# Reordering of work around the main edge loop: index staging on ScalarE, and the carry-cap transpose, fix-up indices and sortedness flag moved behind the loop on TensorE and VectorE

A Trainium2 kernel in raw Bass, reviewed for correctness before it was run.

## The reference

~~~python
import numpy as np
import jax
import jax.numpy as jnp
def _softmax(x, axis=-1):
    return jax.nn.softmax(x, axis=axis)
def _gelu(x):
    return jax.nn.gelu(x, approximate=True)
def _silu(x):
    return jax.nn.silu(x)
def _sigmoid(x):
    return jax.nn.sigmoid(x)
def _layernorm(x, axis=-1, eps=1e-05):
    m = jnp.mean(x, axis=axis, keepdims=True)
    v = jnp.var(x, axis=axis, keepdims=True)
    return (x - m) / jnp.sqrt(v + eps)
def _scatter_add(tgt, idx, src, axis=0):
    return tgt.at[idx].add(src)
def _segment_sum(src, seg, n):
    return jax.ops.segment_sum(src, seg, n)
kernel_name = 'mk_gnn_resnorm_d1_gnn_r8_04a72b'
def setup_inputs(seed: int=0):
    np.random.seed(seed)
    _w = jnp.asarray
    def _rec_inputs():
        import jax
        import jax.numpy as jnp
        _gk = jax.random.key(seed)
        x = -0.0008691 + 1 * jax.random.normal(jax.random.fold_in(_gk, 1), (6250, 128), jnp.float32)
        _s = jax.random.randint(jax.random.fold_in(_gk, 2), (100000,), 0, 6250, jnp.int32)
        _d = jax.random.randint(jax.random.fold_in(_gk, 3), (100000,), 0, 6250, jnp.int32)
        _loop = jnp.arange(6250, dtype=jnp.int32)
        src = jnp.concatenate([_s, _d, _loop])
        dst = jnp.concatenate([_d, _s, _loop])
        _o = jnp.argsort(dst, stable=True)
        src = src[_o]
        dst = dst[_o]
        return (x, src, dst)
    x, src, dst = _rec_inputs()
    def _L0_gnn_setup():
        import jax, jax.numpy as jnp
        import numpy as np
        N_NODES = 1250
        N_EDGES = 80000
        IN_CH = 128
        OUT_CH = 128
        key = jax.random.key(seed)
        k1, k2, k3, k4 = jax.random.split(key, 4)
        x = jax.random.normal(k1, (N_NODES, IN_CH), dtype=jnp.float32)
        edge_index = jax.random.randint(k2, (2, N_EDGES), 0, N_NODES, dtype=jnp.int64)
        bound = 1.0 / np.sqrt(2 * IN_CH)
        W = jax.random.uniform(k3, (OUT_CH, 2 * IN_CH), dtype=jnp.float32, minval=-bound, maxval=bound)
        b = jax.random.uniform(k4, (OUT_CH,), dtype=jnp.float32, minval=-bound, maxval=bound)
        return {'x': x, 'W': W, 'b': b, 'edge_index': edge_index}
    _L0_gnn_all = _L0_gnn_setup()
    _L0_gnn_in = {k: v for k, v in _L0_gnn_all.items() if k in ('W', 'b')}
    del _L0_gnn_all
    return {'x': x, 'src': src, 'dst': dst, 'L0_gnn_W': _L0_gnn_in['W'], 'L0_gnn_b': _L0_gnn_in['b']}
def reference(x, src, dst, L0_gnn_W, L0_gnn_b):
    import jax
    import jax.numpy as jnp
    def _L0_gnn_ref(x, W, b, edge_index):
        import jax, jax.numpy as jnp
        import numpy as np
        N_NODES = 1250
        N_EDGES = 80000
        IN_CH = 128
        OUT_CH = 128
        src, dst = (edge_index[0], edge_index[1])
        x_i = x[dst]
        x_j = x[src]
        feat = jnp.concatenate([x_i, x_j - x_i], axis=-1)
        msg = feat @ W.T + b
        out = jax.ops.segment_max(msg, dst, num_segments=x.shape[0])
        return jnp.where(jnp.isfinite(out), out, 0.0)
    edge_index = jnp.stack([src, dst])
    x = _layernorm(x + _L0_gnn_ref(x, L0_gnn_W, L0_gnn_b, edge_index), axis=-1)
    return x
_drawn_inputs = setup_inputs
def setup_inputs(seed=0):
    import zlib
    import numpy as np
    out = dict(_drawn_inputs(seed))
    spreads = {}
    factors = {}
    for name, (base, spread) in spreads.items():
        noise = np.random.default_rng([zlib.crc32(name.encode()), seed]).standard_normal(out[name].shape)
        drawn = base * np.exp(spread * noise) if base else spread * noise
        out[name] = jnp.asarray(drawn.astype(out[name].dtype))
    for name, factor in factors.items():
        out[name] = (out[name] * factor).astype(out[name].dtype)
    return out
~~~

## The kernel before

This version passed the check below.

~~~python
from contextlib import ExitStack
import concourse.bass as bass
from concourse import mybir
P = 128
F32 = mybir.dt.float32
BF16 = mybir.dt.bfloat16
I32 = mybir.dt.int32
I16 = mybir.dt.int16
ALU = mybir.AluOpType
ACT = mybir.ActivationFunctionType
AX_X = mybir.AxisListType.X
F32_MAX = 3.4028234663852886e38
ROUND = 12582912.0
FAR = float(1 << 20)
EPS = 1e-5
def largest_divisor(n, most):
    return max(d for d in range(1, most + 1) if n % d == 0)
def build(nc, x, src, dst, W, b, out):
    N, D = x.shape
    E, = src.shape
    HI = largest_divisor(N, P - 1)
    LO = N // HI
    EDGE_COLS = -(-E // P)
    LAST_COLS = E - (P - 1) * EDGE_COLS
    U = largest_divisor(EDGE_COLS // 2, 16)
    GU = U - 1
    BLOCKS = EDGE_COLS // U
    PAIRS = BLOCKS // 2
    PICKED = BLOCKS - 2
    assert PAIRS * 2 * U == EDGE_COLS and 0 < LAST_COLS <= EDGE_COLS and D == P
    HISTORY_ROWS = P * EDGE_COLS
    LOWEST_ROW = HISTORY_ROWS
    SPARE_ROW = HISTORY_ROWS + 1
    GROUP = 4
    GROUPS = -(-LO // GROUP)
    CHUNK_GROUPS = [0, 2, 5, 8, 11, GROUPS]
    CHUNKS = len(CHUNK_GROUPS) - 1
    CHUNK_LO = [min(g * GROUP, LO) for g in CHUNK_GROUPS]
    HOTS = 5
    HOT_LO = LO // HOTS
    HALF = P // 2
    WARM_UP = 24
    TAIL = 4
    HI_SPLIT = [(0, HI // 16 * 16), (HI // 16 * 16, HI)]
    EDGE_SPLIT = [(0, 112), (112, P - 1)]
    EDGE_LOADS = 2 * len(EDGE_SPLIT) + 5
    table = nc.dram_tensor("table", [N, D], F32, kind="Internal").ap()
    history = nc.dram_tensor("history", [SPARE_ROW + P, D], F32, kind="Internal").ap()
    history_cols = history[0:HISTORY_ROWS, :].rearrange("(p k) d -> p (k d)", p=P)
    x_rows = x.rearrange("(h l) d -> h (l d)", l=LO)
    table_rows = table.rearrange("(h l) d -> h (l d)", l=LO)
    out_rows = out.rearrange("(h l) d -> h (l d)", l=LO)
    with ExitStack() as ctx:
        def sb(name, shape, dt=F32):
            return ctx.enter_context(nc.sbuf_tensor(name, shape, dt))
        def ps(name, shape):
            return ctx.enter_context(nc.psum_tensor(name, shape, F32))
        def sem(name):
            return ctx.enter_context(nc.semaphore(name))
        x_sb = sb("x_sb", [P, LO, D])
        parts01 = x_sb[:, :, :].rearrange("p l d -> p (l d)").bitcast(BF16).rearrange(
            "p (s l d) -> p s l d", s=2, d=D)
        part2 = sb("part2", [P, LO, D], BF16)
        parts = [parts01[:, 0], parts01[:, 1], part2[:, :, :]]
        xT = sb("xT", [P, LO, HI])
        M = sb("M", [P, LO, D])
        w_sb = sb("w_sb", [P, 2 * D])
        w_diff = sb("w_diff", [P, D])
        w2T = sb("w2T", [P, D])
        wdT = sb("wdT", [P, D])
        b_row = sb("b_row", [1, GROUP * D])
        one_row = sb("one_row", [1, P])
        lowest = sb("lowest", [1, D])
        ident = sb("ident", [P, P])
        before = sb("before", [P, P])
        digit_i = sb("digit_i", [P, P], I32)
        digit = sb("digit", [P, P], BF16)
        zeros = sb("zeros", [P, P], BF16)
        eps = sb("eps", [P, 1])
        node_i = sb("node_i", [P, LO], I32)
        node = sb("node", [P, LO, HALF], I16)
        src_sb = sb("src_sb", [P, EDGE_COLS], I32)
        dst_f = sb("dst_f", [P, EDGE_COLS + 2])
        dst_i = dst_f[:, :].bitcast(I32)
        change = sb("change", [P, EDGE_COLS + 1])
        work = sb("work", [P, EDGE_COLS])
        col_i = work[:, :].bitcast(I32)
        hi_bf = sb("hi_bf", [P, EDGE_COLS], BF16)
        lo_bf = sb("lo_bf", [P, EDGE_COLS], BF16)
        stage = [sb(f"stage{i}", [P, U], I32) for i in range(2)]
        rows = [sb(f"rows{i}", [P, U, D]) for i in range(2)]
        running = [sb(f"running{i}", [P, U, D]) for i in range(2)]
        hot_hi = [sb(f"hot_hi{i}", [P, U, HI], BF16) for i in range(2)]
        hot_lo = [sb(f"hot_lo{i}", [P, U, LO], BF16) for i in range(2)]
        src_wide = sb("src_wide", [P, P])
        src_row = [sb(f"src_row{i}", [P, P], I16) for i in range(2)]
        hot_src = sb("hot_src", [P, 2, LO, P], BF16)
        slow_B = M[:, :, :].rearrange("p l d -> p (l d)")[:, 0:N]
        slow_max = hot_src[:, :, :, :].rearrange("p s l e -> p (s l e)").bitcast(F32)[:, 0:N]
        SLOW_HI = [(h, min(h + 512 // LO, HI)) for h in range(0, HI, 512 // LO)]
        size = rows[0][:, 0:2 * GROUP, :].rearrange("p (s u) d -> p s (u d)", s=2)
        finite = rows[1][:, :, :].rearrange("p u d -> p (u d)").bitcast(I32)
        y = running[0][:, :, :].rearrange("p u d -> p (u d)")
        count = sb("count", [P, LO])
        upto = sb("upto", [P, LO])
        rowsum = sb("rowsum", [P, 1])
        offset = sb("offset", [P, 1])
        end_idx = sb("end_idx", [P, LO], I32)
        nonempty = sb("nonempty", [P, LO])
        ones_lo = sb("ones_lo", [P, LO])
        flags = sb("flags", [P, 2])
        caps = sb("caps", [P, 2])
        full_bc = sb("full_bc", [P, P])
        full_capT = sb("full_capT", [P, P])
        first_end = sb("first_end", [P, 1])
        has_end = sb("has_end", [P, 1])
        falls = sb("falls", [P, 1])
        ones_col = sb("ones_col", [P, 1])
        unsorted_i = sb("unsorted_i", [1, 1], I32)
        base_i = sb("base_i", [P, 2], I32)
        base_f = sb("base_f", [P, 2])
        fix_from = sb("fix_from", [P, 1])
        fix_to = sb("fix_to", [P, 1])
        fix_from_i = sb("fix_from_i", [P, 1], I32)
        fix_to_i = sb("fix_to_i", [P, 1], I32)
        fix_rows = sb("fix_rows", [P, D])
        fixed = sb("fixed", [P, D])
        carryT = sb("carryT", [P, P + 1])
        stats = sb("stats", [P, LO, 6])
        mean_var = sb("mean_var", [P, LO, 2])
        std = sb("std", [P, LO])
        rstd = sb("rstd", [P, LO])
        shift = sb("shift", [P, LO])
        p_xT = [ps(f"p_xT{i}", [P, 512]) for i in range(2)]
        p_picked = p_xT
        p_B = [ps(f"p_B{i}", [P, 512]) for i in range(2)]
        p_A = p_B
        p_w = ps("p_w", [P, 512])
        p_src = p_w
        p_count = ps("p_count", [P, 512])
        p_small = ps("p_small", [P, 512])
        p_carry = ps("p_carry", [P, 512])
        s_const = sem("s_const")
        s_x = [sem(f"s_x{c}") for c in range(CHUNKS)]
        s_x_again = [sem(f"s_x_again{c}") for c in range(CHUNKS)]
        s_w = sem("s_w")
        s_edges_clear = sem("s_edges_clear")
        s_edges = sem("s_edges")
        s_node_i = sem("s_node_i")
        s_node = sem("s_node")
        s_dst = sem("s_dst")
        s_change = sem("s_change")
        s_zeros = sem("s_zeros")
        s_wdiff = sem("s_wdiff")
        s_order = sem("s_order")
        s_porder = sem("s_porder")
        s_unsorted = sem("s_unsorted")
        s_slow_pB = sem("s_slow_pB")
        s_slow_B = sem("s_slow_B")
        s_slow_edges = sem("s_slow_edges")
        s_slow_turned = sem("s_slow_turned")
        s_slow_rows = sem("s_slow_rows")
        s_slow_out = sem("s_slow_out")
        s_pw = sem("s_pw")
        s_wT = sem("s_wT")
        s_pxT = sem("s_pxT")
        s_xT = sem("s_xT")
        s_pB = sem("s_pB")
        s_B = sem("s_B")
        s_part = [sem(f"s_part{i}") for i in range(3)]
        s_rest = [sem(f"s_rest{i}") for i in range(2)]
        s_pA = sem("s_pA")
        s_A = sem("s_A")
        s_table = [sem(f"s_table{c}") for c in range(CHUNKS)]
        s_dve = sem("s_dve")
        s_lowest = sem("s_lowest")
        s_lowest_out = sem("s_lowest_out")
        s_fullbc = sem("s_fullbc")
        s_pfull = sem("s_pfull")
        s_staged = sem("s_staged")
        s_go = sem("s_go")
        s_rows = [sem(f"s_rows{i}") for i in range(2)]
        s_rows_tail = [sem(f"s_rows_tail{i}") for i in range(-(-GU // TAIL))]
        s_steps = sem("s_steps")
        s_hot = sem("s_hot")
        s_counted = sem("s_counted")
        s_wide = sem("s_wide")
        s_psrc = sem("s_psrc")
        s_src_row = sem("s_src_row")
        s_hot_src = sem("s_hot_src")
        s_picked = sem("s_picked")
        s_history = [sem(f"s_history{i}") for i in range(2)]
        s_rowsum = sem("s_rowsum")
        s_poffset = sem("s_poffset")
        s_ends = sem("s_ends")
        s_fix_read = sem("s_fix_read")
        s_pT = sem("s_pT")
        s_carryT = sem("s_carryT")
        s_pcarry = sem("s_pcarry")
        s_fixed = sem("s_fixed")
        s_fix_written = sem("s_fix_written")
        s_max = [sem(f"s_max{g}") for g in range(GROUPS)]
        s_sum = sem("s_sum")
        s_y = sem("s_y")
        s_size = sem("s_size")
        s_finite = sem("s_finite")
        s_var = sem("s_var")
        s_std = sem("s_std")
        s_shift = sem("s_shift")
        s_normed = sem("s_normed")
        s_out = sem("s_out")
        block = ctx.enter_context(nc.Block())
        LAST = (BLOCKS - 1) % 2
        def group_lo(g):
            return g * GROUP, min((g + 1) * GROUP, LO)
        def chunk_of(g):
            return max(c for c in range(CHUNKS) if CHUNK_GROUPS[c] <= g)
        @block.sync
        def _(sp):
            sp.dma_start(w_sb[:, :], W).then_inc(s_w, 16)
            def load_x(c, done):
                for h0, h1 in HI_SPLIT:
                    sp.dma_start(x_sb[h0:h1, CHUNK_LO[c]:CHUNK_LO[c + 1], :],
                                 x_rows[h0:h1, CHUNK_LO[c] * D:CHUNK_LO[c + 1] * D]).then_inc(done, 16)
            for c in range(CHUNKS):
                load_x(c, s_x[c])
            sp.wait_ge(s_edges_clear, 3)
            dst_main = dst[0:(P - 1) * EDGE_COLS].rearrange("(p k) -> p k", k=EDGE_COLS)
            dst_next = dst[EDGE_COLS:EDGE_COLS * P - EDGE_COLS].rearrange("(p k) -> p k", k=EDGE_COLS)
            for p0, p1 in EDGE_SPLIT:
                sp.dma_start(dst_i[p0:p1, 1:EDGE_COLS + 1], dst_main[p0:p1, :]).then_inc(s_edges, 16)
            sp.dma_start(dst_i[P - 1:P, 1:LAST_COLS + 1],
                         dst[(P - 1) * EDGE_COLS:E].rearrange("(a k) -> a k", a=1)).then_inc(s_edges, 16)
            sp.dma_start(dst_i[1:P, 0:1], dst_main[0:P - 1, EDGE_COLS - 1:EDGE_COLS],
                         allow_slow_non_contiguous=True).then_inc(s_edges, 16)
            sp.dma_start(dst_i[0:P - 2, EDGE_COLS + 1:EDGE_COLS + 2], dst_next[:, 0:1],
                         allow_slow_non_contiguous=True).then_inc(s_edges, 16)
            sp.dma_start(dst_i[P - 2:P - 1, EDGE_COLS + 1:EDGE_COLS + 2],
                         dst[(P - 1) * EDGE_COLS:(P - 1) * EDGE_COLS + 1].rearrange("(a k) -> a k", a=1)
                         ).then_inc(s_edges, 16)
            src_main = src[0:(P - 1) * EDGE_COLS].rearrange("(p k) -> p k", k=EDGE_COLS)
            for p0, p1 in EDGE_SPLIT:
                sp.dma_start(src_sb[p0:p1, :], src_main[p0:p1, :]).then_inc(s_edges, 16)
            sp.dma_start(src_sb[P - 1:P, 0:LAST_COLS],
                         src[(P - 1) * EDGE_COLS:E].rearrange("(a k) -> a k", a=1)).then_inc(s_edges, 16)
            for c in range(CHUNKS):
                sp.wait_ge(s_B, CHUNK_GROUPS[c + 1])
                for h0, h1 in HI_SPLIT:
                    sp.dma_start(table_rows[h0:h1, CHUNK_LO[c] * D:CHUNK_LO[c + 1] * D],
                                 M[h0:h1, CHUNK_LO[c]:CHUNK_LO[c + 1], :]).then_inc(s_table[c], 16)
            for k in range(GROUP):
                sp.dma_start(b_row[0:1, k * D:(k + 1) * D], b.rearrange("(a d) -> a d", a=1)).then_inc(s_w, 16)
            sp.wait_ge(s_lowest, 1)
            sp.dma_start(history[LOWEST_ROW:LOWEST_ROW + 1, :], lowest[0:1, :]).then_inc(s_lowest_out, 16)
            def write_history(j, par, u0=0, u1=U):
                sp.wait_ge(s_steps, j * U + u1)
                sp.dma_start(history_cols[:, bass.ds(j * (U * D) + u0 * D, (u1 - u0) * D)],
                             running[par][:, u0:u1, :].rearrange("p u d -> p (u d)")
                             ).then_inc(s_history[par], 16)
            with sp.Fori(0, PAIRS - 1) as i:
                for par in range(2):
                    write_history(i * 2 + par, par)
            write_history(BLOCKS - 2, 0)
            write_history(BLOCKS - 1, 1, 0, 2 * TAIL)
            write_history(BLOCKS - 1, 1, 2 * TAIL, U)
            sp.wait_ge(s_picked, PICKED)
            sp.wait_ge(s_fix_read, 16)
            for c in range(CHUNKS):
                load_x(c, s_x_again[c])
            for g in range(GROUPS):
                l0, l1 = group_lo(g)
                sp.wait_ge(s_normed, l1)
                for h0, h1 in HI_SPLIT:
                    sp.dma_start(out_rows[h0:h1, l0 * D:l1 * D], M[h0:h1, l0:l1, :]).then_inc(s_out, 16)
            sp.wait_ge(s_out, 16 * len(HI_SPLIT) * GROUPS)
        @block.gpsimd
        def _(pool):
            pool.memset(ident[:, :], 0.0).then_inc(s_const, 1)
            pool.memset(before[:, :], 0.0).then_inc(s_const, 1)
            pool.memset(dst_i[:, LAST_COLS + 1:EDGE_COLS + 2], N).then_inc(s_edges_clear, 1)
            pool.memset(dst_i[:, 0:1], -1).then_inc(s_edges_clear, 1)
            pool.memset(src_sb[:, LAST_COLS:EDGE_COLS], 0).then_inc(s_edges_clear, 1)
            pool.wait_ge(s_const, 2)
            pool.affine_select(out=ident[:, :], in_=ident[:, :], compare_op=ALU.not_equal, fill=1.0,
                               base=0, pattern=[[-1, P]], channel_multiplier=1).then_inc(s_const, 1)
            pool.affine_select(out=before[:, :], in_=before[:, :], compare_op=ALU.is_ge, fill=1.0,
                               base=0, pattern=[[-1, P]], channel_multiplier=1).then_inc(s_const, 1)
            pool.iota(digit_i[:, :], pattern=[[1, P]], base=0, channel_multiplier=0).then_inc(s_const, 1)
            pool.iota(col_i, pattern=[[1, EDGE_COLS]], base=0, channel_multiplier=0).then_inc(s_const, 1)
            pool.iota(base_i[:, 0:1], pattern=[[0, 1]], base=0, channel_multiplier=EDGE_COLS).then_inc(s_const, 1)
            pool.iota(base_i[:, 1:2], pattern=[[0, 1]], base=SPARE_ROW, channel_multiplier=1
                      ).then_inc(s_const, 1)
            pool.iota(node_i[:, :], pattern=[[1, LO]], base=0, channel_multiplier=LO).then_inc(s_node_i, 1)
            pool.wait_ge(s_node_i, 1)
            pool.tensor_copy(node[:, :, :], node_i[:, :].unsqueeze(2).to_broadcast([P, LO, HALF])
                             ).then_inc(s_node, 1)
            pool.wait_ge(s_edges, 16 * EDGE_LOADS)
            pool.tensor_copy(dst_f[:, :], dst_i[:, :]).then_inc(s_dst, 1)
            for c in range(CHUNKS):
                pool.wait_ge(s_table[c], 16 * len(HI_SPLIT))
            def gather_row(par, u, landed):
                pool.indirect_dma_start(
                    out=rows[par][:, u, :], out_offset=None, in_=table[:, :],
                    in_offset=bass.IndirectOffsetOnAxis(ap=stage[par][:, u:u + 1], axis=0),
                ).then_inc(landed, 16)
            def clear_to_gather(j):
                pool.wait_ge(s_staged, j + 1)
                pool.wait_ge(s_steps, (j - 1) * U)
                pool.sem_inc(s_go, 1)
            for par in range(2):
                pool.wait_ge(s_staged, par + 1)
                for u in range(U):
                    gather_row(par, u, s_rows[par])
            with pool.Fori(1, PAIRS - 1) as i:
                for par in range(2):
                    clear_to_gather(i * 2 + par)
                    for u in range(GU):
                        gather_row(par, u, s_rows[par])
            clear_to_gather(BLOCKS - 2)
            for u in range(GU):
                gather_row(0, u, s_rows[0])
            clear_to_gather(BLOCKS - 1)
            for u in range(GU):
                gather_row(1, u, s_rows_tail[u // TAIL])
            for par in range(2):
                pool.wait_ge(s_history[par], 16 * (PAIRS + par))
            pool.wait_ge(s_lowest_out, 16)
            pool.indirect_dma_start(
                out=fix_rows[:, :], out_offset=None, in_=history[0:HISTORY_ROWS, :],
                in_offset=bass.IndirectOffsetOnAxis(ap=fix_from_i[:, 0:1], axis=0)).then_inc(s_fix_read, 16)
            pool.wait_ge(s_fixed, 1)
            pool.indirect_dma_start(
                out=history[:, :], out_offset=bass.IndirectOffsetOnAxis(ap=fix_to_i[:, 0:1], axis=0),
                in_=fixed[:, :], in_offset=None).then_inc(s_fix_written, 16)
            pool.wait_ge(s_fix_written, 16)
            pool.wait_ge(s_ends, 1)
            unsorted = pool.value_load(unsorted_i[0:1, 0:1], min_val=0, max_val=1)
            with pool.If(unsorted > 0):
                pool.wait_ge(s_slow_rows, GROUPS + 1)
                for h0, h1 in HI_SPLIT:
                    pool.dma_start(history[0:N, :].rearrange("(h l) d -> h (l d)", l=LO)[h0:h1, :],
                                   M[h0:h1, :, :].rearrange("p l d -> p (l d)")).then_inc(s_slow_out, 16)
                pool.wait_ge(s_slow_out, 16 * len(HI_SPLIT))
            for g in range(GROUPS):
                l0, l1 = group_lo(g)
                for l in range(l0, l1):
                    pool.indirect_dma_start(
                        out=M[:, l, :], out_offset=None, in_=history[0:LOWEST_ROW + 1, :],
                        in_offset=bass.IndirectOffsetOnAxis(ap=end_idx[:, l:l + 1], axis=0),
                    ).then_inc(s_max[g], 16)
        @block.scalar
        def _(act):
            for g in range(GROUPS):
                l0, l1 = group_lo(g)
                act.wait_ge(s_pB, g + 1)
                act.copy(M[0:HI, l0:l1, :].rearrange("p l d -> p (l d)"),
                         p_B[g % 2][0:HI, 0:(l1 - l0) * D]).then_inc(s_B, 1)
            def stage_block(j, i, par, first):
                if not first:
                    act.wait_ge(s_rows[par], (i - 1) * (16 * GU) + 16 * U)
                act.copy(stage[par][:, :], src_sb[:, bass.ds(j * U, U)]).then_inc(s_staged, 1)
            def src_to_row(q, par):
                if isinstance(q, int) and q == 0:
                    pass
                else:
                    act.wait_ge(s_psrc, q)
                act.copy(src_wide[:, :], src_sb[:, bass.ds(q * U + (2 * U + GU), 1)].to_broadcast([P, P])
                         ).then_inc(s_wide, 1)
                act.wait_ge(s_psrc, q + 1)
                if not (isinstance(q, int) and q < 2):
                    act.wait_ge(s_hot_src, (q - 1) * HOTS)
                act.copy(src_row[par][:, :], p_src[:, 0:P]).then_inc(s_src_row, 1)
            act.wait_ge(s_edges, 16 * EDGE_LOADS)
            for par in range(2):
                stage_block(par, 0, par, True)
            act.wait_ge(s_pxT, GROUPS)
            act.wait_ge(s_B, GROUPS)
            for n in range(3):
                for c in range(CHUNKS):
                    l0, l1 = CHUNK_LO[c], CHUNK_LO[c + 1]
                    if n:
                        act.wait_ge(s_rest[n - 1], c + 1)
                    act.copy(parts[n][0:HI, l0:l1, :], M[0:HI, l0:l1, :]).then_inc(s_part[n], 1)
            for q in range(2):
                src_to_row(q, q)
            with act.Fori(1, PAIRS - 1) as i:
                for par in range(2):
                    stage_block(i * 2 + par, i, par, False)
                    src_to_row(i * 2 + par, par)
            for par in range(2):
                stage_block(BLOCKS - 2 + par, PAIRS - 1, par, False)
            def scale_and_shift(g):
                l0, l1 = group_lo(g)
                act.wait_ge(s_shift, g + 1)
                for l in range(l0, l1):
                    act.activation(M[0:HI, l, :], x_sb[0:HI, l, :], ACT.Identity,
                                   scale=rstd[0:HI, l:l + 1], bias=shift[0:HI, l:l + 1]).then_inc(s_normed, 1)
            for g in range(GROUPS):
                l0, l1 = group_lo(g)
                w = (l1 - l0) * D
                act.wait_ge(s_sum, g + 1)
                if g >= 2:
                    act.wait_ge(s_finite, g - 1)
                act.activation(size[0:HI, g % 2, 0:w], M[0:HI, l0:l1, :].rearrange("p l d -> p (l d)"),
                               ACT.Abs).then_inc(s_size, 1)
                if g:
                    scale_and_shift(g - 1)
                act.wait_ge(s_var, g + 1)
                act.activation(std[0:HI, l0:l1], mean_var[0:HI, l0:l1, 1], ACT.Sqrt,
                               bias=eps[0:HI, 0:1]).then_inc(s_std, 1)
            scale_and_shift(GROUPS - 1)
        @block.tensor
        def _(pe):
            pe.wait_ge(s_zeros, 1)
            for _ in range(WARM_UP):
                pe.matmul(p_count[:, 0:P], zeros[:, :], zeros[:, :], start=True, stop=True)
            pe.wait_ge(s_const, 4)
            pe.wait_ge(s_wdiff, 1)
            pe.transpose(p_w[:, 0:D], w_sb[:, D:2 * D], ident[:, :]).then_inc(s_pw, 1)
            pe.transpose(p_w[:, D:2 * D], w_diff[:, :], ident[:, :]).then_inc(s_pw, 1)
            def transpose_x(g):
                l0, l1 = group_lo(g)
                pe.wait_ge(s_x[chunk_of(g)], 16 * len(HI_SPLIT))
                if g >= 2:
                    pe.wait_ge(s_xT, g - 1)
                for l in range(l0, l1):
                    mm = pe.transpose(p_xT[g % 2][:, (l - l0) * HI:(l - l0 + 1) * HI],
                                      x_sb[0:HI, l, :], ident[0:HI, 0:HI])
                mm.then_inc(s_pxT, 1)
            def project_B(g):
                l0, l1 = group_lo(g)
                pe.wait_ge(s_xT, g + 1)
                if g == 0:
                    pe.wait_ge(s_wT, 2)
                if g >= 2:
                    pe.wait_ge(s_B, g - 1)
                for l in range(l0, l1):
                    mm = pe.matmul(p_B[g % 2][0:HI, (l - l0) * D:(l - l0 + 1) * D], xT[:, l, :], w2T[:, :],
                                   start=True, stop=True)
                mm.then_inc(s_pB, 1)
            transpose_x(0)
            for g in range(GROUPS):
                if g + 1 < GROUPS:
                    transpose_x(g + 1)
                project_B(g)
            def turn_src(q):
                pe.wait_ge(s_wide, q + 1)
                if not (isinstance(q, int) and q == 0):
                    pe.wait_ge(s_src_row, q)
                pe.transpose(p_src[:, 0:P], src_wide[:, :], ident[:, :]).then_inc(s_psrc, 1)
            def pick_rows(q, par):
                if not (isinstance(q, int) and q < 2):
                    pe.wait_ge(s_steps, (q + 1) * U)
                for l in range(LO):
                    if l % HOT_LO == 0:
                        pe.wait_ge(s_hot_src, q * HOTS + (l // HOT_LO + 1))
                    for n in range(3):
                        mm = pe.matmul(p_picked[par][:, 0:D], hot_src[0:HI, par, l, :], parts[n][0:HI, l, :],
                                       start=(l == 0 and n == 0), stop=(l == LO - 1 and n == 2))
                mm.then_inc(s_picked, 1)
            def count_block(j, par):
                pe.wait_ge(s_hot, (j + 1) * 2)
                for u in range(U):
                    mm = pe.matmul(p_count[0:HI, 0:LO], hot_hi[par][:, u, :], hot_lo[par][:, u, :],
                                   start=False, stop=False, skip_group_check=True)
                mm.then_inc(s_counted, 1)
            pe.matmul(p_count[0:HI, 0:LO], zeros[:, 0:HI], zeros[:, 0:LO], start=True, stop=False,
                      skip_group_check=True)
            turn_src(0)
            turn_src(1)
            pe.wait_ge(s_part[2], CHUNKS)
            pick_rows(0, 0)
            turn_src(2)
            pe.wait_ge(s_fullbc, 1)
            pe.transpose(p_small[:, 0:P], full_bc[:, :], ident[:, :]).then_inc(s_pfull, 1)
            pick_rows(1, 1)
            for j in range(3):
                count_block(j, j % 2)
            def rows_and_counts(j, par):
                turn_src(j)
                count_block(j, par)
                pick_rows(j - 1, 1 - par)
            rows_and_counts(3, 1)
            pe.wait_ge(s_order, 1)
            pe.matmul(p_small[0:1, P + 1:P + 2], falls[:, 0:1], ones_col[:, 0:1],
                      start=True, stop=True).then_inc(s_porder, 1)
            with pe.Fori(2, PAIRS - 1) as i:
                for par in range(2):
                    rows_and_counts(i * 2 + par, par)
            count_block(BLOCKS - 2, 0)
            count_block(BLOCKS - 1, 1)
            pick_rows(PICKED - 1, 1)
            pe.wait_ge(s_rowsum, 1)
            pe.matmul(p_small[0:HI, P:P + 1], before[0:HI, 0:HI], rowsum[0:HI, 0:1],
                      start=True, stop=True).then_inc(s_poffset, 1)
            pe.wait_ge(s_steps, EDGE_COLS)
            pe.transpose(p_carry[:, 0:P], running[LAST][:, U - 1, :], ident[:, :]).then_inc(s_pT, 1)
            pe.wait_ge(s_carryT, 1)
            pe.transpose(p_carry[:, P:2 * P], carryT[:, 0:P], ident[:, :]).then_inc(s_pcarry, 1)
            pe.wait_ge(s_unsorted, 1)
            unsorted = pe.value_load(unsorted_i[0:1, 0:1], min_val=0, max_val=1)
            with pe.If(unsorted > 0):
                for c, (h0, h1) in enumerate(SLOW_HI):
                    if c >= 2:
                        pe.wait_ge(s_slow_B, c - 1)
                    pe.matmul(p_B[c % 2][:, 0:(h1 - h0) * LO], w2T[:, :],
                              xT[:, :, h0:h1].rearrange("c l h -> c h l"),
                              start=True, stop=True).then_inc(s_slow_pB, 1)
                pe.wait_ge(s_slow_edges, 1)
                for g in range(GROUPS):
                    l0, l1 = group_lo(g)
                    if g >= 2:
                        pe.wait_ge(s_slow_rows, g - 1)
                    for l in range(l0, l1):
                        mm = pe.transpose(p_B[g % 2][0:HI, (l - l0) * D:(l - l0 + 1) * D],
                                          slow_max[:, :].rearrange("p (h l) -> p h l", l=LO)[:, :, l],
                                          ident[:, :])
                    mm.then_inc(s_slow_turned, 1)
                pe.wait_ge(s_slow_rows, GROUPS)
            pe.wait_ge(s_w, 16 * (1 + GROUP))
            for g in range(GROUPS):
                l0, l1 = group_lo(g)
                if g >= 2:
                    pe.wait_ge(s_sum, g - 1)
                pe.matmul(p_A[g % 2][0:HI, 0:(l1 - l0) * D], one_row[0:1, 0:HI], b_row[0:1, 0:(l1 - l0) * D],
                          start=True, stop=False, skip_group_check=True)
                for l in range(l0, l1):
                    mm = pe.matmul(p_A[g % 2][0:HI, (l - l0) * D:(l - l0 + 1) * D], xT[:, l, :], wdT[:, :],
                                   start=False, stop=True, skip_group_check=True)
                mm.then_inc(s_pA, 1)
        @block.vector
        def _(dve):
            done = [0]
            def chain(ins):
                done[0] += 1
                ins.then_inc(s_dve, 1)
                dve.wait_ge(s_dve, done[0])
            dve.memset(zeros[:, :], 0.0).then_inc(s_zeros, 1)
            dve.memset(lowest[:, :], -F32_MAX).then_inc(s_lowest, 1)
            dve.memset(eps[:, :], EPS)
            dve.memset(ones_lo[:, :], 1.0)
            dve.memset(ones_col[:, :], 1.0)
            dve.memset(one_row[:, :], 1.0)
            dve.memset(end_idx[:, :], 0)
            dve.memset(carryT[:, 0:1], 0.0)
            chain(dve.memset(running[1][:, U - 1, :], 0.0))
            dve.wait_ge(s_w, 16)
            dve.tensor_tensor(w_diff[:, :], w_sb[:, 0:D], w_sb[:, D:2 * D], ALU.subtract).then_inc(s_wdiff, 1)
            dve.wait_ge(s_pw, 2)
            dve.tensor_copy(w2T[:, :], p_w[:, 0:D]).then_inc(s_wT, 1)
            dve.tensor_copy(wdT[:, :], p_w[:, D:2 * D]).then_inc(s_wT, 1)
            for g in range(GROUPS):
                l0, l1 = group_lo(g)
                dve.wait_ge(s_pxT, g + 1)
                dve.tensor_copy(xT[:, l0:l1, :].rearrange("p l h -> p (l h)"),
                                p_xT[g % 2][:, 0:(l1 - l0) * HI]).then_inc(s_xT, 1)
            dve.wait_ge(s_dst, 1)
            dve.wait_ge(s_const, 8)
            chain(dve.tensor_tensor(change[:, :], dst_f[:, 1:EDGE_COLS + 2], dst_f[:, 0:EDGE_COLS + 1],
                                    ALU.not_equal))
            chain(dve.tensor_copy(work[:, :], col_i))
            dve.tensor_reduce(flags[:, 1:2], change[:, 0:EDGE_COLS], AX_X, ALU.max)
            chain(dve.scalar_tensor_tensor(out=work[:, :], in0=change[:, 1:EDGE_COLS + 1], scalar=-FAR,
                                           in1=work[:, :], op0=ALU.mult, op1=ALU.add))
            dve.tensor_reduce(first_end[:, :], work[:, :], AX_X, ALU.min)
            chain(dve.tensor_copy(flags[:, 0:1], change[:, 0:1]))
            chain(dve.memset(change[:, 0:1], 1.0))
            for t in (change, flags):
                o = caps if t is flags else change
                chain(dve.tensor_scalar(o[:, :], t[:, :], -2.0, 1.0, ALU.mult, ALU.add))
                chain(dve.tensor_scalar(o[:, :], o[:, :], F32_MAX, None, ALU.mult))
            dve.tensor_copy(full_bc[:, :], caps[:, 1:2].to_broadcast([P, P])).then_inc(s_fullbc, 1)
            def subtract_part(n):
                for c in range(CHUNKS):
                    l0, l1 = CHUNK_LO[c], CHUNK_LO[c + 1]
                    dve.wait_ge(s_part[n], c + 1)
                    if n == 0:
                        dve.wait_ge(s_table[c], 16 * len(HI_SPLIT))
                    dve.tensor_tensor(M[0:HI, l0:l1, :], M[0:HI, l0:l1, :], parts[n][0:HI, l0:l1, :],
                                      ALU.subtract).then_inc(s_rest[n], 1)
            def one_hot_src(q, par):
                dve.wait_ge(s_src_row, q + 1)
                if not (isinstance(q, int) and q < 2):
                    dve.wait_ge(s_picked, q - 1)
                row = src_row[par][:, :].rearrange("p (a e) -> p a e", e=HALF)
                for h in range(HOTS):
                    l0 = h * HOT_LO
                    dve.tensor_tensor(
                        hot_src[:, par, l0:l0 + HOT_LO, :].rearrange("p l (a e) -> p l a e", e=HALF),
                        row.unsqueeze(1).to_broadcast([P, HOT_LO, 2, HALF]),
                        node[:, l0:l0 + HOT_LO, :].unsqueeze(2).to_broadcast([P, HOT_LO, 2, HALF]),
                        ALU.is_equal).then_inc(s_hot_src, 1)
            def one_hots_dst(j, par):
                if not (isinstance(j, int) and j < 2):
                    dve.wait_ge(s_counted, j - 1)
                for hot, dig, width in ((hot_hi, hi_bf, HI), (hot_lo, lo_bf, LO)):
                    dve.tensor_tensor(hot[par][:, :, :],
                                      dig[:, bass.ds(j * U, U)].unsqueeze(2).to_broadcast([P, U, width]),
                                      digit[:, 0:width].unsqueeze(1).to_broadcast([P, U, width]),
                                      ALU.is_equal).then_inc(s_hot, 1)
            def fold(j, i, par, tail=False):
                first = isinstance(j, int) and j < 2
                if not tail:
                    dve.wait_ge(s_rows[par], i * (16 * GU) + 16 * U)
                if not first:
                    dve.wait_ge(s_history[par], i * 16)
                for u in range(U):
                    earlier = running[par][:, u - 1, :] if u else running[1 - par][:, U - 1, :]
                    row = rows[par][:, u, :]
                    if tail and u < GU and u % TAIL == 0:
                        dve.wait_ge(s_rows_tail[u // TAIL], 16 * (min(u + TAIL, GU) - u))
                    if u == GU and not first:
                        dve.wait_ge(s_picked, j - 1)
                        row = p_picked[par][:, 0:D]
                    if not (first and j == 0 and u == 0):
                        dve.wait_ge(s_steps, j * U + u)
                    dve.scalar_tensor_tensor(out=running[par][:, u, :], in0=earlier,
                                             scalar=change[:, bass.ds(j * U + u, 1)],
                                             in1=row, op0=ALU.min, op1=ALU.max).then_inc(s_steps, 1)
            subtract_part(0)
            dst_own = dst_f[:, 1:EDGE_COLS + 1]
            dve.tensor_copy(digit[:, :], digit_i[:, :])
            chain(dve.tensor_scalar(work[:, :], dst_own, (LO - 1) / 2.0, 1.0 / LO, ALU.subtract, ALU.mult))
            chain(dve.tensor_scalar(work[:, :], work[:, :], ROUND, None, ALU.add))
            chain(dve.tensor_scalar(work[:, :], work[:, :], ROUND, None, ALU.subtract))
            subtract_part(1)
            fold(0, 0, 0)
            dve.wait_ge(s_node, 1)
            one_hot_src(0, 0)
            dve.tensor_copy(hi_bf[:, :], work[:, :])
            chain(dve.scalar_tensor_tensor(out=lo_bf[:, :], in0=work[:, :], scalar=-float(LO), in1=dst_own,
                                           op0=ALU.mult, op1=ALU.add))
            one_hots_dst(0, 0)
            fold(1, 0, 1)
            one_hot_src(1, 1)
            one_hots_dst(1, 1)
            fold(2, 1, 0)
            for j in range(2, 5):
                one_hots_dst(j, j % 2)
            def block_work(j, i, par):
                one_hot_src(j - 1, 1 - par)
                fold(j, i, par)
                one_hots_dst(j + 2, par)
            block_work(3, 1, 1)
            chain(dve.tensor_copy(base_f[:, :], base_i[:, :]))
            chain(dve.tensor_scalar(has_end[:, :], first_end[:, :], 0.0, None, ALU.is_lt))
            chain(dve.scalar_tensor_tensor(out=first_end[:, :], in0=has_end[:, :], scalar=FAR,
                                           in1=first_end[:, :], op0=ALU.mult, op1=ALU.add))
            chain(dve.tensor_tensor(fix_from[:, :], first_end[:, :], base_f[:, 0:1], ALU.add))
            chain(dve.tensor_tensor(fix_to[:, :], fix_from[:, :], base_f[:, 1:2], ALU.subtract))
            chain(dve.scalar_tensor_tensor(out=fix_to[:, :], in0=fix_to[:, :], scalar=has_end[:, 0:1],
                                           in1=base_f[:, 1:2], op0=ALU.mult, op1=ALU.add))
            dve.tensor_copy(fix_from_i[:, :], fix_from[:, :])
            chain(dve.tensor_copy(fix_to_i[:, :], fix_to[:, :]))
            dve.wait_ge(s_pfull, 1)
            chain(dve.tensor_copy(full_capT[:, :], p_small[:, 0:P]))
            chain(dve.tensor_tensor(work[:, :], dst_f[:, 1:EDGE_COLS + 1], dst_f[:, 0:EDGE_COLS], ALU.is_lt))
            dve.tensor_reduce(falls[:, :], work[:, :], AX_X, ALU.max).then_inc(s_order, 1)
            dve.wait_ge(s_porder, 1)
            dve.tensor_scalar(unsorted_i[:, :], p_small[0:1, P + 1:P + 2], 0.0, None, ALU.is_gt
                              ).then_inc(s_unsorted, 1)
            with dve.Fori(2, PAIRS - 1) as i:
                for par in range(2):
                    block_work(i * 2 + par, i, par)
            one_hot_src(PICKED - 1, 1)
            fold(BLOCKS - 2, PAIRS - 1, 0)
            dve.wait_ge(s_counted, BLOCKS)
            chain(dve.tensor_copy(count[0:HI, :], p_count[0:HI, 0:LO]))
            chain(dve.tensor_tensor_scan(upto[0:HI, :], ones_lo[0:HI, :], count[0:HI, :], 0.0,
                                         ALU.mult, ALU.add))
            dve.tensor_copy(rowsum[0:HI, :], upto[0:HI, LO - 1:LO]).then_inc(s_rowsum, 1)
            chain(dve.tensor_scalar(nonempty[0:HI, :], count[0:HI, :], 0.0, None, ALU.is_gt))
            chain(dve.tensor_scalar(upto[0:HI, :], upto[0:HI, :], -1.0 - LOWEST_ROW, None, ALU.add))
            fold(BLOCKS - 1, PAIRS - 1, 1, tail=True)
            dve.wait_ge(s_poffset, 1)
            chain(dve.tensor_copy(offset[0:HI, :], p_small[0:HI, P:P + 1]))
            chain(dve.scalar_tensor_tensor(out=upto[0:HI, :], in0=upto[0:HI, :], scalar=offset[0:HI, 0:1],
                                           in1=nonempty[0:HI, :], op0=ALU.add, op1=ALU.mult))
            dve.tensor_scalar(end_idx[0:HI, :], upto[0:HI, :], float(LOWEST_ROW), None, ALU.add
                              ).then_inc(s_ends, 1)
            dve.wait_ge(s_pT, 1)
            dve.tensor_tensor_scan(carryT[:, 1:P + 1], full_capT[:, :], p_carry[:, 0:P], 0.0,
                                   ALU.min, ALU.max).then_inc(s_carryT, 1)
            dve.wait_ge(s_pcarry, 1)
            dve.wait_ge(s_fix_read, 16)
            dve.scalar_tensor_tensor(out=fixed[:, :], in0=p_carry[:, P:2 * P], scalar=caps[:, 0:1],
                                     in1=fix_rows[:, :], op0=ALU.min, op1=ALU.max).then_inc(s_fixed, 1)
            dve.wait_ge(s_unsorted, 1)
            unsorted = dve.value_load(unsorted_i[0:1, 0:1], min_val=0, max_val=1)
            with dve.If(unsorted > 0):
                for c, (h0, h1) in enumerate(SLOW_HI):
                    dve.wait_ge(s_slow_pB, c + 1)
                    dve.tensor_copy(slow_B[:, h0 * LO:h1 * LO], p_B[c % 2][:, 0:(h1 - h0) * LO]
                                    ).then_inc(s_slow_B, 1)
                dve.memset(slow_max, -F32_MAX)
                dve.drain()
                with dve.Fori(0, E) as e:
                    s = dve.value_load(src[bass.ds(e, 1)].rearrange("(a k) -> a k", a=1), min_val=0, max_val=N - 1)
                    d = dve.value_load(dst[bass.ds(e, 1)].rearrange("(a k) -> a k", a=1), min_val=0, max_val=N - 1)
                    dve.tensor_tensor(slow_max[:, bass.ds(d, 1)], slow_max[:, bass.ds(d, 1)],
                                      slow_B[:, bass.ds(s, 1)], ALU.max)
                    dve.drain()
                dve.memset(falls[:, :], 0.0).then_inc(s_slow_edges, 1)
                for g in range(GROUPS):
                    l0, l1 = group_lo(g)
                    dve.wait_ge(s_slow_turned, g + 1)
                    dve.tensor_copy(M[0:HI, l0:l1, :].rearrange("p l d -> p (l d)"),
                                    p_B[g % 2][0:HI, 0:(l1 - l0) * D]).then_inc(s_slow_rows, 1)
                dve.wait_ge(s_fix_written, 16)
                dve.tensor_copy(end_idx[0:HI, :], node_i[0:HI, :]).then_inc(s_slow_rows, 1)
            def norm_factors(g):
                l0, l1 = group_lo(g)
                dve.wait_ge(s_std, g + 1)
                chain(dve.reciprocal(rstd[0:HI, l0:l1], std[0:HI, l0:l1]))
                dve.scalar_tensor_tensor(out=shift[0:HI, l0:l1], in0=mean_var[0:HI, l0:l1, 0], scalar=-1.0,
                                         in1=rstd[0:HI, l0:l1], op0=ALU.mult, op1=ALU.mult).then_inc(s_shift, 1)
            for g in range(GROUPS):
                l0, l1 = group_lo(g)
                w = (l1 - l0) * D
                m = M[0:HI, l0:l1, :].rearrange("p l d -> p (l d)")
                xs = x_sb[0:HI, l0:l1, :].rearrange("p l d -> p (l d)")
                dve.wait_ge(s_max[g], 16 * (l1 - l0))
                dve.wait_ge(s_pA, g + 1)
                dve.wait_ge(s_x_again[chunk_of(g)], 16 * len(HI_SPLIT))
                dve.tensor_tensor(m, m, p_A[g % 2][0:HI, 0:w], ALU.add).then_inc(s_sum, 1)
                if g:
                    norm_factors(g - 1)
                dve.wait_ge(s_sum, g + 1)
                dve.tensor_tensor(y[0:HI, 0:w], m, xs, ALU.add).then_inc(s_y, 1)
                dve.wait_ge(s_size, g + 1)
                dve.tensor_scalar(finite[0:HI, 0:w], size[0:HI, g % 2, 0:w], F32_MAX, None, ALU.is_lt
                                  ).then_inc(s_finite, 1)
                dve.wait_ge(s_finite, g + 1)
                dve.wait_ge(s_y, g + 1)
                chain(dve.copy_predicated(xs, finite[0:HI, 0:w], y[0:HI, 0:w]))
                for l in range(l0, l1):
                    s = dve.bn_stats(stats[0:HI, l, :], x_sb[0:HI, l, :])
                chain(s)
                for l in range(l0, l1):
                    s = dve.bn_aggr(mean_var[0:HI, l, :], stats[0:HI, l, :])
                s.then_inc(s_var, 1)
            norm_factors(GROUPS - 1)
_INS = ['x', 'src', 'dst', 'L0_gnn_W', 'L0_gnn_b']
_OUTS = [((6250, 128), 'float32')]
def kernel(**inputs):
    import numpy as np
    import concourse.bacc as bacc
    from concourse.bass_utils import run_bass_kernel_spmd
    nc = bacc.Bacc("TRN2", target_bir_lowering=False, num_devices=1)
    arrays, args = {}, []
    for name in _INS:
        a = np.ascontiguousarray(inputs[name])
        arrays[f"in_{name}_dram"] = a
        args.append(nc.dram_tensor(f"in_{name}_dram", a.shape, mybir.dt.from_np(a.dtype), kind="ExternalInput").ap())
    for i, (shape, dtype) in enumerate(_OUTS):
        args.append(nc.dram_tensor(f"out_{i}_dram", shape, mybir.dt.from_np(np.dtype(dtype)), kind="ExternalOutput").ap())
    build(nc, *args)
    r = run_bass_kernel_spmd(nc, [arrays], core_ids=[0])
    return r.results[0]["out_0_dram"]
~~~

## The change

The change gets the main block loop started sooner and keeps the gathers fed. ScalarE now stages the gather indices of both blocks of a pair before it turns either of the trip's two picked source columns, so GpSimd can issue its gathers earlier. One-off work that only the epilogue needs (fix-up row indices, the transposed cap row, the test for unsorted `dst`) moves from the loop's prologue to after the loop. The arithmetic is meant to stay the same.

~~~diff
--- before.py
+++ after.py
@@ -385,8 +385,9 @@
                 src_to_row(q, q)
             with act.Fori(1, PAIRS - 1) as i:
                 for par in range(2):
                     stage_block(i * 2 + par, i, par, False)
+                for par in range(2):
                     src_to_row(i * 2 + par, par)
             for par in range(2):
                 stage_block(BLOCKS - 2 + par, PAIRS - 1, par, False)
             def scale_and_shift(g):
@@ -470,27 +471,27 @@
             turn_src(1)
             pe.wait_ge(s_part[2], CHUNKS)
             pick_rows(0, 0)
             turn_src(2)
-            pe.wait_ge(s_fullbc, 1)
-            pe.transpose(p_small[:, 0:P], full_bc[:, :], ident[:, :]).then_inc(s_pfull, 1)
             pick_rows(1, 1)
             for j in range(3):
                 count_block(j, j % 2)
             def rows_and_counts(j, par):
                 turn_src(j)
                 count_block(j, par)
                 pick_rows(j - 1, 1 - par)
             rows_and_counts(3, 1)
+            with pe.Fori(2, PAIRS - 1) as i:
+                for par in range(2):
+                    rows_and_counts(i * 2 + par, par)
+            pe.wait_ge(s_fullbc, 1)
+            pe.transpose(p_small[:, 0:P], full_bc[:, :], ident[:, :]).then_inc(s_pfull, 1)
+            count_block(BLOCKS - 2, 0)
+            count_block(BLOCKS - 1, 1)
+            pick_rows(PICKED - 1, 1)
             pe.wait_ge(s_order, 1)
             pe.matmul(p_small[0:1, P + 1:P + 2], falls[:, 0:1], ones_col[:, 0:1],
                       start=True, stop=True).then_inc(s_porder, 1)
-            with pe.Fori(2, PAIRS - 1) as i:
-                for par in range(2):
-                    rows_and_counts(i * 2 + par, par)
-            count_block(BLOCKS - 2, 0)
-            count_block(BLOCKS - 1, 1)
-            pick_rows(PICKED - 1, 1)
             pe.wait_ge(s_rowsum, 1)
             pe.matmul(p_small[0:HI, P:P + 1], before[0:HI, 0:HI], rowsum[0:HI, 0:1],
                       start=True, stop=True).then_inc(s_poffset, 1)
             pe.wait_ge(s_steps, EDGE_COLS)
@@ -641,8 +642,13 @@
                 one_hot_src(j - 1, 1 - par)
                 fold(j, i, par)
                 one_hots_dst(j + 2, par)
             block_work(3, 1, 1)
+            with dve.Fori(2, PAIRS - 1) as i:
+                for par in range(2):
+                    block_work(i * 2 + par, i, par)
+            one_hot_src(PICKED - 1, 1)
+            fold(BLOCKS - 2, PAIRS - 1, 0)
             chain(dve.tensor_copy(base_f[:, :], base_i[:, :]))
             chain(dve.tensor_scalar(has_end[:, :], first_end[:, :], 0.0, None, ALU.is_lt))
             chain(dve.scalar_tensor_tensor(out=first_end[:, :], in0=has_end[:, :], scalar=FAR,
                                            in1=first_end[:, :], op0=ALU.mult, op1=ALU.add))
@@ -651,20 +657,12 @@
             chain(dve.scalar_tensor_tensor(out=fix_to[:, :], in0=fix_to[:, :], scalar=has_end[:, 0:1],
                                            in1=base_f[:, 1:2], op0=ALU.mult, op1=ALU.add))
             dve.tensor_copy(fix_from_i[:, :], fix_from[:, :])
             chain(dve.tensor_copy(fix_to_i[:, :], fix_to[:, :]))
+            chain(dve.tensor_tensor(work[:, :], dst_f[:, 1:EDGE_COLS + 1], dst_f[:, 0:EDGE_COLS], ALU.is_lt))
+            dve.tensor_reduce(falls[:, :], work[:, :], AX_X, ALU.max).then_inc(s_order, 1)
             dve.wait_ge(s_pfull, 1)
             chain(dve.tensor_copy(full_capT[:, :], p_small[:, 0:P]))
-            chain(dve.tensor_tensor(work[:, :], dst_f[:, 1:EDGE_COLS + 1], dst_f[:, 0:EDGE_COLS], ALU.is_lt))
-            dve.tensor_reduce(falls[:, :], work[:, :], AX_X, ALU.max).then_inc(s_order, 1)
-            dve.wait_ge(s_porder, 1)
-            dve.tensor_scalar(unsorted_i[:, :], p_small[0:1, P + 1:P + 2], 0.0, None, ALU.is_gt
-                              ).then_inc(s_unsorted, 1)
-            with dve.Fori(2, PAIRS - 1) as i:
-                for par in range(2):
-                    block_work(i * 2 + par, i, par)
-            one_hot_src(PICKED - 1, 1)
-            fold(BLOCKS - 2, PAIRS - 1, 0)
             dve.wait_ge(s_counted, BLOCKS)
             chain(dve.tensor_copy(count[0:HI, :], p_count[0:HI, 0:LO]))
             chain(dve.tensor_tensor_scan(upto[0:HI, :], ones_lo[0:HI, :], count[0:HI, :], 0.0,
                                          ALU.mult, ALU.add))
@@ -684,8 +682,11 @@
             dve.wait_ge(s_pcarry, 1)
             dve.wait_ge(s_fix_read, 16)
             dve.scalar_tensor_tensor(out=fixed[:, :], in0=p_carry[:, P:2 * P], scalar=caps[:, 0:1],
                                      in1=fix_rows[:, :], op0=ALU.min, op1=ALU.max).then_inc(s_fixed, 1)
+            dve.wait_ge(s_porder, 1)
+            dve.tensor_scalar(unsorted_i[:, :], p_small[0:1, P + 1:P + 2], 0.0, None, ALU.is_gt
+                              ).then_inc(s_unsorted, 1)
             dve.wait_ge(s_unsorted, 1)
             unsorted = dve.value_load(unsorted_i[0:1, 0:1], min_val=0, max_val=1)
             with dve.If(unsorted > 0):
                 for c, (h0, h1) in enumerate(SLOW_HI):
~~~

## The check

The check is the build for the chip, then a run in the instruction-level simulator with its race detector on. The run must end, and the outputs must be finite and agree with the reference within bounds. The ways it can end:

A. it passes
B. a data race: two accesses to the same memory (SBUF, PSUM or DRAM) that nothing orders, a PSUM bank conflict among them
C. a semaphore race: a wait that different increments can meet, or an increment or clear that is not ordered with a wait and can change what the wait sees
D. deadlock or hang: instructions wait on each other for ever, whether the build finds the cycle, the simulator stops, or the run times out
E. NaN or inf turns up in an output or on the way
F. wrong values: finite, but they differ from the reference by more than the check allows
G. a read of memory that was never written or still holds another tile's data, or an access out of bounds
H. the build refuses the kernel: no space, an operand or instruction that the hardware rules do not allow, or a check of the builder such as low-precision accumulation
I. the chip stops the program with an error

## The review, before the run

Sizes: HI=125, LO=50, EDGE_COLS=1612, U=13, GU=12, BLOCKS=124, PAIRS=62, PICKED=122.

**ScalarE reorder.** `stage_block(2i+1)` now precedes `src_to_row(2i)`.
- It waits for `s_rows[1]` to reach (i-1)·192+208, which means block 2i-1 has landed.
- That gather needs `s_staged` ≥ 2i and `s_steps` ≥ (2i-2)·13, so fold 2i-3 and pick 2i-5.
- Those rest on `src_to_row(2i-5)` and `src_to_row(2i-4)`, from earlier trips. There is no cycle.
- At i=1 only the unconditional gathers of blocks 0 and 1 are needed.
- `stage[par]` is still rewritten only after its gathers land. Totals of `s_staged`, `s_wide` and `s_src_row` are unchanged.

**Progress after the loop.** No hang found.
- TensorE gives `s_pfull` right after `rows_and_counts(121)`, which needs only `block_work(121)`.
- `count_block(122)` and `count_block(123)` need `s_hot` 246 and 248, supplied by `block_work(120)` and `block_work(121)`.
- `pick_rows(121)` needs `s_steps` 1586 and the last `one_hot_src`; both precede the VectorE waits.
- TensorE sends `s_pcarry` before it waits on `s_unsorted`.

**Fix-up indices.** `fix_from_i` and `fix_to_i` are now written after fold 122. GpSimd waits for `s_history[1]` ≥ 16·63. Those DMAs waited for the steps of fold 123, later on VectorE, so this is ordered.

**`work`, `falls`, `full_bc`.** `work` was already consumed into `hi_bf` and `lo_bf`. `falls` is guarded by `s_order`. `full_bc` is written once.

**`p_small` bank.** Three TensorE writes share it: the cap transpose in columns 0:128, `p_small[0:HI, P:P+1]`, and the flag sum at `p_small[0:1, P+1:P+2]`.
- Previously VectorE copied `full_capT` out of the bank, chained, and only then computed `falls` with `.then_inc(s_order, 1)`. TensorE's `wait_ge(s_order, 1)` therefore also covered that read.
- Now `s_order` is raised before `dve.wait_ge(s_pfull, 1)` and `dve.tensor_copy(full_capT[:, :], p_small[:, 0:P])`.
- TensorE's other waits before the flag matmul are `s_hot`, `s_steps` ≥ 1586 and `s_hot_src`. All are met before that copy.
- A TensorE write at partition 0 is thus unordered with a VectorE read of the same bank and quadrant. The Trainium skill's PSUM page makes that a collision even at different columns.
- The offset matmul waits for `s_rowsum`, after the copy, and is safe. Its `start=True` clears bits, not the flag sum's data.

**`unsorted_i`.** VectorE now writes it last, after `fixed`. Three engines load it.
- TensorE and VectorE both wait for `s_unsorted`.
- GpSimd waits only for `s_fixed`, `s_fix_written` and `pool.wait_ge(s_ends, 1)` before `pool.value_load(unsorted_i[0:1, 0:1], ...)`.
- Before the change, the write preceded the `end_idx` instruction that raises `s_ends`, so that wait covered it.
- Now both `s_ends` and `s_fixed` are raised by instructions ahead of the flag's write. No semaphore orders GpSimd's load after it.
- The roughly 2 µs scatter between `s_fixed` and the load probably lets the write win in time, so values would look right. Elapsed time is not an order. This is a write and a read of the same four bytes.

**Values and uninitialised reads.** The arithmetic is identical, and in likely timing the flag is written before its load. Wrong values, NaN and never-written reads are therefore unlikely to appear first. No new operand forms or allocations are added.

The least trusted place is the relocated flag chain: the `p_small` bank reused on an `s_order` that no longer covers the cap copy, and GpSimd's load of `unsorted_i` behind `s_ends`. Either is enough for the race detector.

Chances: A 5%, B 87%, C 2%, D 2%, E 0.5%, F 1%, G 1.5%, H 0.5%, I 0.5%.

Forecast: B.

## The result

The version failed with a data race.

~~~text
PsumBankConflict: PSUM bank conflict (core 0): PE WRITE(p_small) and the earlier DVE READ(p_small) both use PSUM bank 6, partitions 0-31, and nothing orders them: the earlier instruction is DVE instruction #2521 and engine PE is only synchronized with DVE instructions through #2520. Two engines may not access one 2048-byte PSUM bank within the same 32-partition quadrant at the same time, reads included and whether or not their bytes overlap (here partitions 0-127 on DVE and 0-0 on PE): the bank is one single-ported RAM per partition and the hardware does not arbitrate. On trn2 the NEFF runs to completion and NRT reports TRAINIUM_NC_ERROR_TYPE_PSUM_COLLISION (NRT_EXEC_COMPLETED_WITH_ERR, code 1004), a colliding read can return corrupted data and a colliding Activation or DVE write is mostly dropped; measured for every pairing of a PE write, an Activation read or write and a DVE read or write in one block, clean across quadrants and across banks. Order the two with a semaphore wait, or put them on different banks. (neuron-cc's scheduler fences such pairs, in a pass concourse does not run; Tile serializes the accesses to each PSUM bank.)
Prior Instruction I-2959 : DVE TensorCopy wait:S[s_pfull]>=1 out=[dt.float32@full_capT_set:[[128, 128], [1, 128]]] in=[dt.float32@p_small_set:[[512, 128], [1, 128]]]  update:S[s_dve]++1
Current Instruction I-2198 :  PE Matmult wait:S[s_order]>=1 out=[dt.float32@p_small_set+129:[[512, 1], [1, 1]]] in=[dt.float32@ones_col_set:[[1, 128], [1, 1]], dt.float32@falls_set:[[1, 128], [1, 1]]] start_tensor_calc=True stop_tensor_calc=True tile_size=(128, 32) tile_position=(0, 0)  update:S[s_porder]++1
~~~

## The repair

A later version passed the same check. Against the failing version:

~~~diff
--- before.py
+++ after.py
@@ -137,6 +137,7 @@
         p_A = p_B
         p_w = ps("p_w", [P, 512])
         p_src = p_w
+        p_order = p_w
         p_count = ps("p_count", [P, 512])
         p_small = ps("p_small", [P, 512])
         p_carry = ps("p_carry", [P, 512])
@@ -334,6 +335,7 @@
                 in_=fixed[:, :], in_offset=None).then_inc(s_fix_written, 16)
             pool.wait_ge(s_fix_written, 16)
             pool.wait_ge(s_ends, 1)
+            pool.wait_ge(s_unsorted, 1)
             unsorted = pool.value_load(unsorted_i[0:1, 0:1], min_val=0, max_val=1)
             with pool.If(unsorted > 0):
                 pool.wait_ge(s_slow_rows, GROUPS + 1)
@@ -489,7 +491,7 @@
             count_block(BLOCKS - 1, 1)
             pick_rows(PICKED - 1, 1)
             pe.wait_ge(s_order, 1)
-            pe.matmul(p_small[0:1, P + 1:P + 2], falls[:, 0:1], ones_col[:, 0:1],
+            pe.matmul(p_order[0:1, 0:1], falls[:, 0:1], ones_col[:, 0:1],
                       start=True, stop=True).then_inc(s_porder, 1)
             pe.wait_ge(s_rowsum, 1)
             pe.matmul(p_small[0:HI, P:P + 1], before[0:HI, 0:HI], rowsum[0:HI, 0:1],
@@ -676,6 +678,9 @@
                                            in1=nonempty[0:HI, :], op0=ALU.add, op1=ALU.mult))
             dve.tensor_scalar(end_idx[0:HI, :], upto[0:HI, :], float(LOWEST_ROW), None, ALU.add
                               ).then_inc(s_ends, 1)
+            dve.wait_ge(s_porder, 1)
+            dve.tensor_scalar(unsorted_i[:, :], p_order[0:1, 0:1], 0.0, None, ALU.is_gt
+                              ).then_inc(s_unsorted, 1)
             dve.wait_ge(s_pT, 1)
             dve.tensor_tensor_scan(carryT[:, 1:P + 1], full_capT[:, :], p_carry[:, 0:P], 0.0,
                                    ALU.min, ALU.max).then_inc(s_carryT, 1)
@@ -683,9 +688,6 @@
             dve.wait_ge(s_fix_read, 16)
             dve.scalar_tensor_tensor(out=fixed[:, :], in0=p_carry[:, P:2 * P], scalar=caps[:, 0:1],
                                      in1=fix_rows[:, :], op0=ALU.min, op1=ALU.max).then_inc(s_fixed, 1)
-            dve.wait_ge(s_porder, 1)
-            dve.tensor_scalar(unsorted_i[:, :], p_small[0:1, P + 1:P + 2], 0.0, None, ALU.is_gt
-                              ).then_inc(s_unsorted, 1)
             dve.wait_ge(s_unsorted, 1)
             unsorted = dve.value_load(unsorted_i[0:1, 0:1], min_val=0, max_val=1)
             with dve.If(unsorted > 0):
~~~

## Which parts matter

Each of these was run through the same check:

- the repair without its part at lines 337 to 337 (from `unsorted = pool.value_load(unsorted_i[0:1, 0:1], min_val=0, max_val=1)`) of the failing version: passed the check
- the repair without its part at lines 679 to 679 (from `dve.wait_ge(s_pT, 1)`) of the failing version: deadlocked ("DeadlockException: Deadlock detected! / simulate(): machine quiescent with 14 timeline(s) still parked — deadlock: /   core 0 I-144: parked on SemWait { wait: SyncWait { sync_type: semaphore, id: 198, ant_name: Some("s_normed"), wait_mode: sem_ge_imm, wait_value: Some(4), wait_reg: None }, receive_overhead_ns: 0 }")
- the repair without its part at lines 686 to 688 (from `dve.wait_ge(s_porder, 1)`) of the failing version: failed with a data race ("RaceCondition: Single-core race (core 0) / WRITE(unsorted_i) without proper synchronization with prior op READ(unsorted_i) which is PE_sequencer instruction #21382, but this WRITE is only synchronized with PE_sequencer instructions through #21381. / Prior Instruction I-2208 :  PE TensorLoad wait:S[s_unsorted]>=1 out=[R[PE_tmp_load_unsorted_i_2207]] in=[dt.int32@unsorted_i_set:[[1, 1], [1, 1]]] ")
- only the part of the repair at lines 140 to 140 (from `p_count = ps("p_count", [P, 512])`) of the failing version: failed with a data race, as before
- only the part of the repair at lines 337 to 337 (from `unsorted = pool.value_load(unsorted_i[0:1, 0:1], min_val=0, max_val=1)`) of the failing version: failed with a data race, as before
- only the part of the repair at lines 686 to 688 (from `dve.wait_ge(s_porder, 1)`) of the failing version: failed with a data race, as before

## Why

**The fault.** Three TensorE results share the PSUM bank `p_small`: the cap transpose in columns 0 to 127, the offset in column `P`, and the sortedness sum in `p_small[0:1, P + 1:P + 2]`. VectorE reads the first with `dve.tensor_copy(full_capT[:, :], p_small[:, 0:P])`.

Before the change, VectorE made that copy, chained, and only then ran the reduction of `falls` that raises `s_order`. TensorE's `pe.wait_ge(s_order, 1)` therefore also covered the read. The change put the `is_lt` comparison and the reduction ahead of `dve.wait_ge(s_pfull, 1)` and the copy. No line was lost, but `s_order` no longer covered the copy.

Nothing else stands between the two. TensorE's other waits ahead of the flag matmul, such as `s_steps` at 1586 and the last `s_hot_src`, are met by VectorE work earlier than the copy. The message fits: TensorE is synchronized through VectorE instruction #2520, and the read is #2521. The copy waits on `s_pfull` and the matmul on `s_order`. Both instructions run once, outside the loops. The columns differ, but the bank and partition 0's quadrant are the same.

**What removes it.** The matmul now writes `p_order[0:1, 0:1]`, and `p_order = p_w` names another bank. This is a cure, because the two instructions no longer share a bank. The new place is ordered too. ScalarE's last read of `p_w` raises `s_src_row`. VectorE's last `one_hot_src` waits for that and raises `s_hot_src`, and `pick_rows(PICKED - 1, 1)` waits for `s_hot_src` before the flag matmul. The alias alone failed as before. No shown run isolates the matmul line, so its role rests on the message and the code.

**The flag's new place.** The hunk at 679 evaluates the flag from `p_order`, and the one at 686 to 688 deletes the old evaluation. The two belong together.

- Without the first, nothing increments `s_unsorted`. TensorE waits for it after the carry transposes, GpSimd before its load, and VectorE before its own load. ScalarE then lacks `s_sum`, and SyncE is parked on `s_normed`, as the deadlock text shows.
- Without the second, the flag is written twice. TensorE's load is released by the first write, and the second write is unordered with that load, as the race text says.

**GpSimd's load.** In the failing version VectorE wrote `unsorted_i` after the instructions that raise `s_ends` and `s_fixed`, while GpSimd waited only for those, for `s_fix_written` and for earlier work. By the code this is a second unordered pair. The repair closes it twice: the write now precedes `s_fixed`, and `pool.wait_ge(s_unsorted, 1)` is added. The repair without that wait passed, so for this check the earlier write suffices and the wait is redundant there. The wait alone failed as before, because it leaves the bank conflict in place.

**Unrelated.** The ScalarE reorder and the late fix-up indices stay in the repaired version, which passes.

**Not settled.** No run removes the bank conflict and keeps the failing version's single late flag write with GpSimd's load unguarded, so the checker was never seen to report the second pair. Making the `full_capT` copy before the reduction that raises `s_order`, with GpSimd's wait on `s_unsorted`, should also work: not run.

## On a chip

Yes, if the two accesses overlap: the Trainium skill's PSUM page says the hardware does not arbitrate, the run ends with status 1004, and a colliding read mostly gets wrong data, which here could corrupt `full_capT` and the carries built from it. The code makes overlap plausible, since `s_order` is raised just before the copy, but the matmul writes one column and no run on a chip is shown, so how often it would strike is open. For the unordered load of `unsorted_i`, the harm would be a wrong branch on GpSimd; that rests on the code alone.

## The review in hindsight

The review was right in letter and place. The deciding step was to ask what `s_order` used to cover besides `falls`: "TensorE's `wait_ge(s_order, 1)` therefore also covered that read." It then checked that TensorE's other late waits are met before the copy, and compared by bank and quadrant instead of by column. That is the pair the tool reported.

Its second suspect, GpSimd's load of `unsorted_i` behind `s_ends`, is supported by the code, and the repair orders it. "Either is enough for the race detector" goes further than the runs do, because the checker stopped at the bank conflict in every run that kept it. The list of TensorE's waits leaves out `s_fullbc`, which VectorE raises long before the copy, so the conclusion is unaffected.

Clearing the ScalarE reorder and the late fix-up indices was right: both remain in the version that passes.

## What to carry to other kernels

When an instruction that raises a semaphore is moved earlier on its engine, list everything that used to run before it: a wait on that semaphore may have silently covered those instructions as well. Compare PSUM accesses by bank and 32-partition quadrant, not by column, so small results parked in one bank need an order between any two accesses by different engines in the same quadrant. When a flag's write moves later, find each engine that loads it and check that its wait is raised by the write or by something ordered after it. Here the added wait could be dropped and the check still passed, because the repair had also moved the write ahead of the instruction that raises `s_fixed`.
